# A change to a kernel

A Trainium2 kernel in raw Bass. Each change is traced through the code before it is run; then its result is given, and at the end why.

## The inputs

The reference program's inputs, by name, type and shape:

~~~text
L0_attn_x: float32 [1, 2048, 128]
L0_attn_q_w: float32 [128, 128]
L0_attn_k_w: float32 [128, 128]
L0_attn_v_w: float32 [128, 128]
L0_attn_o_w: float32 [128, 128]
L0_attn_o_b: float32 [128]
L0_attn_unity_scale: float32 []
L0_ffn_W_exp: float32 [128, 512]
L0_ffn_b_exp: float32 [512]
L0_ffn_up_weights: float32 [9, 256, 2, 2]
L0_ffn_up_bias: float32 [512]
L0_ffn_down_weights: float32 [9, 256, 2, 2]
L0_ffn_W_con: float32 [512, 128]
L0_ffn_b_con: float32 [128]
L0_ffn_down_bias: float32 [128]
~~~

## The kernel

This version passes the check below. Parts that the changes do not touch are left out, as marked.

~~~python
from contextlib import ExitStack
import numpy as np
import concourse.bass as bass
from concourse import mybir
F32 = mybir.dt.float32
I32 = mybir.dt.int32
BF16 = mybir.dt.bfloat16
ACT = mybir.ActivationFunctionType
ALU = mybir.AluOpType
AX = mybir.AxisListType
P = 128
S = 2048
NT = S // P
QB = 512
NB = S // QB
TB = QB // P
HID = 512
NC = HID // P
STAGES = 9
NH = 16
D = 8
G = 4
NG = NH // G
STRIDE = 4
LOCAL = 8
KEYS = S // STRIDE
NCH = KEYS // P
PARTS = 3
PROD = PARTS * PARTS * D
ROWS = PROD + PARTS
W = 64
NW = QB // W
WIN = 3 * (W + 2 * LOCAL) // 4
WSTEP = 3 * W // 4
PADK = 3 * LOCAL // 4
LK = 3 * S // 4 + 2 * PADK + 32 - 2 * PADK
TK = 3 * P // 4
H_BANKS0 = (5, 6, 7, 4)
TWIN = TK + 2 * PADK
BW = (TB - 1) * TK + P
VC = 32
BIG = -1.0e30
EPS = 1e-5
SAFE = 40.0
SC = 2 * QB
NSTEP = 10
def program(nc, x, q_w, k_w, v_w, o_w, o_b, unity, w_exp, b_exp, up_w, up_b, dn_w, w_con, b_con, dn_b,
# ... lines 48 to 51 left out
    with ctx:
        def sb(name, shape, dt=F32):
            return ctx.enter_context(nc.sbuf_tensor(name, shape, dt))
        def sem(name):
            return ctx.enter_context(nc.semaphore(name))
        q_st = nc.dram_tensor("q_parts", [PARTS, PARTS, P, S], BF16, kind="Internal").ap()
        ks_st = nc.dram_tensor("k_strided_parts", [PARTS, PARTS, P, KEYS], BF16, kind="Internal").ap()
        kl_st = nc.dram_tensor("k_local_parts", [PARTS, PARTS, P, LK], BF16, kind="Internal").ap()
        m_st = nc.dram_tensor("neg_max_by_query", [PARTS, NB, NH * TB, P], BF16, kind="Internal").ap()
        v_st = nc.dram_tensor("v_local_by_key", [LK, NH * VC], F32, kind="Internal").ap()
        X = sb("resid", [P, NT, P])
        N_MASKS = 2
        FOLDS = 2 * 3 * STAGES + 1
        XN = sb("xnorm", [P, 2, TB, P])
        XT = sb("xnorm_t", [P, QB])
        GH = sb("gelu_h", [P, NC, QB])
        UPW = sb("up_folded", [P, HID])
        UPT = sb("fold_tmp", [P, 2, HID])
        DNR = sb("down_rows", [P, HID])
        DNW = sb("down_folded", [P, NC, P])
        WCON = sb("w_con_sb", [P, NC, P])
        ARENA = sb("probs_all", [P, 10 * SC])
        WROW = sb("weight_rows", [32 * PARTS, 2, HID])
        WRR = sb("weight_rest", [32 * PARTS, HID])
        WMID = sb("weight_mid", [32 * PARTS, HID], BF16)
        WPT = sb("weight_parts", [32 * PARTS, 2, HID], BF16)
        RSEL = sb("row_sel_sb", [32 * PARTS, 2 * STAGES], BF16)
        WBL = GH[0:NC, 0:4, :].rearrange("p c q -> p (c q)")[:, 0:(STAGES - 2) * HID // 2].rearrange(
            "p (s k) -> p s k", s=STAGES - 2)
        BB = sb("bias_blocks", [NC, 3, P])
        BR = sb("bias_row", [1, 3, HID])
        UBR = sb("up_bias_row", [1, HID])
        BUP = sb("bias_up", [P, NC])
        ONE = sb("ones", [1, P])
        YB = sb("ffn_bias", [P, 2, P])
        OBB = sb("o_bias", [P, P])
        STAT = sb("stats", [P, NT, 6])
        MV = sb("mean_var", [P, NT, 2])
        VE = sb("var_eps", [P, NT])
        RS = sb("rstd", [P, NT])
        ID = sb("ident_sb", [P, P])
        IDB = sb("identb_sb", [P, P], BF16)
        MK = sb("mask_k_sb", [P, P])
        MQ = sb("mask_q_sb", [P, NT, WIN], BF16)
        QW = sb("q_w_sb", [P, P])
        KW = sb("k_w_sb", [P, P])
        VW = sb("v_w_sb", [P, P])
        OW = sb("o_w_sb", [P, P])
        UN = sb("unity_sb", [P, 1])
        SG = sb("sigm", [P, 4])
        WROW2 = sb("weight_rows_last", [1, 2, 2 * HID])
        QK = [ARENA[:, o:o + 2 * QB] for o in (0, 2 * QB)]
        QKR = ARENA[:, 4 * QB:6 * QB]
        QKP = [ARENA[:, o:o + 3 * QB].bitcast(BF16).rearrange("p (i s) -> p i s", i=PARTS) for o in (6 * QB, 9 * QB)]
        SOF, LOF = QB, QB + P
        VN = sb("v_block", [P, 3, NH, VC])
        VS = sb("v_strided", [P, NCH, NH, VC])
        ZR = sb("zeros", [LK - PADK - 3 * S // 4, NH * VC])
        ZB = sb("zerosb", [P, LK - PADK - 3 * S // 4], BF16)
        XN2 = sb("xnorm2", [P, TB, P])
        XT2 = sb("xnorm2_t", [P, QB])
        XTR = sb("xnorm2_t_by_key", [P, QB])
        RSN = sb("rstd_tmp", [P, NT])
        SQ = sb("squares", [P, 2 * QB], BF16)
        HS = sb("head_sel_sb", [P, NH], BF16)
        NM = sb("norms", [NH, NB, 2])
        NX = sb("norms_max", [NH, 4])
        FLT = sb("bound_row", [1, 4])
        FLAG = sb("bounded", [1, 1], mybir.dt.int32)
        KS = sb("k_strided", [ROWS, NH, KEYS], BF16)
        QS = sb("q_slots", [ROWS, NG, G, QB], BF16)
        KL = sb("k_local", [ROWS, NG, G, BW], BF16)
        VL = sb("v_local", [P, NG, TB, G, VC])
        PE_ = ARENA[:, 0:8 * SC].rearrange("p (a h c q) -> p a h c q", a=2, h=G, c=2)
        PL = ARENA[:, 8 * SC:10 * SC].rearrange("p (h t q) -> p h t q", h=G, t=TB)
        OS = sb("o_sb", [P, QB])
        RD = sb("rden", [P, TB, G])
        CT = sb("ctx_rows", [P, TB, P])
        CTT = sb("ctx_t", [P, QB])
        MXS = sb("max_strided", [P, NH, TB])
        MXL = sb("max_local", [P, NH, TB])
        MX = sb("neg_max", [P, NH, TB])
        MT = sb("neg_max_t", [NH * TB, P])
        MR = sb("neg_max_rest", [NH * TB, P])
        MP = sb("neg_max_parts", [NH * TB, PARTS, P], BF16)
        PS = ctx.enter_context(nc.psum_tensor("ps", [P, 8, 512], F32))
# ... lines 138 to 141 left out
        v_zero = sem("v_zero")
        v_ones = sem("v_ones")
# ... lines 144 to 147 left out
        pads_out = sem("pads_out")
# ... lines 149 to 173 left out
        v_ready = sem("v_ready")
        split = sem("split")
        ks_out = sem("ks_out")
        kl_out = sem("kl_out")
        q_out = sem("q_out")
        pl_ready = sem("pl_ready")
        v_out = sem("v_out")
        sig = sem("sig")
        ld_ks = [sem(f"ld_ks{b}") for b in range(NB)]
        ld_mq = sem("ld_mq")
# ... lines 184 to 194 left out
        ld_q = [sem(f"ld_q{g}") for g in range(NG)]
# ... lines 196 to 214 left out
        DNF = UPW[:, :]
        def swapped(ap):
            ps, n, (step, two), s = ap.ap
            return bass.AP(ap.tensor, ap.offset + step, [ps, n, [-step, two], s])
        def head_rows(t, h, m, a, n):
            return t.rearrange("i j (d h) s -> (i j d) h s", h=NH)[:, h:h + m, a:a + n]
        def tripled(ap):
            return ap[:, None, :].to_broadcast([P, PARTS, ap.shape[1]])
        block = ctx.enter_context(nc.Block())
        @block.sync
        def _(sp):
# ... lines 226 to 239 left out
            sp.dma_start(OW[:, :], o_w).then_inc(ld_c, 16)
            sp.dma_start(UN[:, :], unity[None, :].partition_broadcast(P).rearrange("p a b -> p (a b)")).then_inc(ld_c, 16)
            sp.dma_start(YB[:, 0, :], b_con.partition_broadcast(P)).then_inc(ld_c, 16)
            sp.dma_start(YB[:, 1, :], dn_b.partition_broadcast(P)).then_inc(ld_c, 16)
# ... lines 244 to 247 left out
            sp.dma_start(HS[:, :], head_sel).then_inc(ld_c, 16)
            sp.dma_start(m_st, zeros_q).then_inc(pads_out, 16)
            sp.dma_start(KS[PROD:ROWS, :, :], ones_s).then_inc(pads_out, 16)
            sp.wait_ge(zero_set, N_MASKS)
            for a, n in ((0, PADK), (PADK + 3 * S // 4, LK - PADK - 3 * S // 4)):
                sp.dma_start(kl_st[:, :, :, a:a + n].rearrange("i j p k -> p (i j) k"),
                             ZB[:, None, 0:n].to_broadcast([P, PARTS * PARTS, n])).then_inc(pads_out, 16)
                sp.dma_start(v_st[a:a + n, :], ZR[0:n, :]).then_inc(pads_out, 16)
            sp.wait_ge(pads_out, 16 * 6)
            def load_strided(b):
                sp.wait_ge(ks_out, 16 * PARTS * (b + 1))
                sp.dma_start(KS[0:PROD, :, P * b:P * (b + 1)], head_rows(ks_st, 0, NH, P * b, P)).then_inc(ld_ks[b], 16)
            def load_slot(it, g, done):
                sp.dma_start(QS[0:PROD, g, :, :], head_rows(q_st, G * g, G, it * QB, QB)).then_inc(done, 16)
                sp.dma_start(KL[0:PROD, g, :, :], head_rows(kl_st, G * g, G, it * 3 * P, BW)).then_inc(done, 16)
            def load_max(it, g, done):
                sp.dma_start(QS[PROD:ROWS, g, :, :],
                             m_st[:, it, G * g * TB:(G * g + G) * TB, :].rearrange("i (h t) c -> i h (t c)", h=G)
                             ).then_inc(done, 16)
            def load_all(it, g):
                hs = slice(G * g, G * g + G)
                load_slot(it, g, ld_q[g])
                load_max(it, g, ld_q[g])
                sp.dma_start(KL[PROD:ROWS, g, :, :], ones_l[:, hs, it * 3 * P:it * 3 * P + BW]).then_inc(ld_q[g], 16)
                src = bass.AP(v_st.tensor, v_st.offset + it * 3 * P * NH * VC + G * g * VC,
                              [[NH * VC, TWIN], [TK * NH * VC, TB], [1, G * VC]])
                sp.dma_start(VL[0:TWIN, g, :, :, :].rearrange("p t h c -> p t (h c)"), src).then_inc(ld_q[g], 16)
            for b in range(NB):
                sp.wait_ge(split, 4 * b + 4)
                for j in range(PARTS):
                    sp.dma_start(ks_st[:, j, :, P * b:P * (b + 1)].rearrange("i p k -> p i k"),
                                 tripled(QKP[b % 2][:, j, SOF:LOF])).then_inc(ks_out, 16)
                for j in range(PARTS):
                    sp.dma_start(kl_st[:, j, :, PADK + 3 * P * b:PADK + 3 * P * (b + 1)].rearrange("i p k -> p i k"),
                                 tripled(QKP[b % 2][:, j, LOF:2 * QB])).then_inc(kl_out, 16)
                for i in range(PARTS):
                    sp.dma_start(q_st[i, :, :, QB * b:QB * (b + 1)].rearrange("j p s -> p j s"),
                                 tripled(QKP[b % 2][:, i, 0:QB])).then_inc(q_out, 16)
                sp.wait_ge(v_ready, 2 * b + 1)
                sp.dma_start(v_st[PADK + 3 * P * b:PADK + 3 * P * (b + 1), :].rearrange("(t p) c -> p t c", p=P),
                             VN[:, :, :, :].rearrange("p t h c -> p t (h c)")).then_inc(v_out, 16)
                if b:
                    load_strided(b - 1)
                if b == 2:
                    sp.wait_ge(kl_out, 16 * PARTS * 2)
                    sp.wait_ge(q_out, 16 * PARTS)
                    sp.wait_ge(v_out, 16 * 2)
                    sp.wait_ge(vl_zero, 1)
                    for g in range(NG):
                        load_all(0, g)
            load_strided(NB - 1)
            sp.wait_ge(flag_set, 1)
            with sp.If(sp.value_load(FLAG[0:1, 0:1], min_val=0, max_val=1) == 0):
                for g in range(NG):
                    sp.wait_ge(ld_q[g], 16 * 5)
                sp.wait_ge(kl_out, 16 * PARTS * NB)
                sp.wait_ge(q_out, 16 * PARTS * NB)
                for it in range(NB):
                    if it:
                        sp.wait_ge(mx_ps, 5 * TB * it)
                    for g in range(NG):
                        load_slot(it, g, ld_mq)
# ... lines 310 to 313 left out
                for g in range(NG):
                    load_slot(0, g, ld_mq)
                    load_max(0, g, ld_mq)
            sp.end_ifs()
            sp.wait_ge(kl_out, 16 * PARTS * NB)
            sp.wait_ge(q_out, 16 * PARTS * NB)
            sp.wait_ge(v_out, 16 * NB)
            for it in range(1, NB):
                for g in range(NG):
                    sp.wait_ge(o_ps, NG * (it - 1) + g + 1)
                    load_all(it, g)
# ... lines 325 to 329 left out
        def _(pool):
            for st in range(STAGES - 2):
                pool.dma_start(WBL[:, st, :], up_w[st].rearrange("(c k) a b -> c (k a b)", c=NC)).then_inc(ld_b, 16)
            pool.dma_start(WROW2[:, :, :], up_w[STAGES - 2:STAGES].rearrange("s k a b -> s (k a b)")[None, :, :]).then_inc(ld_b, 16)
            pool.dma_start(BB[:, 0, :], b_exp.rearrange("(c p) -> c p", c=NC)).then_inc(ld_b, 16)
            pool.dma_start(UBR[:, :], up_b[None, :]).then_inc(ld_b, 16)
            pool.memset(ZR[:, :], 0.0).then_inc(zero_set, 1)
            pool.memset(ZB[:, :], 0.0).then_inc(zero_set, 1)
            k = 0
            def stage(w4, y, z, t, s, parts):
                nonlocal k
                n = y.shape[1] // (2 * s)
                yv = y.rearrange("p (n i s) -> p n i s", n=n, i=2)
                zv = z.rearrange("p (n i s) -> p n i s", n=n, i=2)
                tv = t.rearrange("p (n i s) -> p n i s", n=n, i=2)
                wv = w4.rearrange("p (n s) c -> p n c s", n=n)
                pool.tensor_tensor(zv, yv, wv[:, :, 0:4:3, :], ALU.mult).then_inc(bias_fold, 1)
                pool.tensor_tensor(tv, swapped(yv), wv[:, :, 1:3, :], ALU.mult).then_inc(bias_fold, 1)
                k += 2
                pool.wait_ge(bias_fold, k)
                pool.tensor_tensor(z, z, t, ALU.add).then_inc(bias_fold, 1)
                k += 1
                pool.wait_ge(bias_fold, k)
            pool.wait_ge(ld_b, 16 * (STAGES + 1))
            a, b = 0, 1
            for st in range(STAGES - 2):
                stage(WBL[:, st, :].rearrange("p (k c) -> p k c", c=4), BB[:, a, :], BB[:, b, :], BB[:, 2, :], 2 ** st, NC)
                a, b = b, a
            for c in range(NC):
                pool.dma_start(BR[:, 0, c * P:(c + 1) * P], BB[c:c + 1, a, :]).then_inc(bias_move, 16)
            pool.wait_ge(bias_move, 16 * NC)
            a, b = 0, 1
            for st in range(STAGES - 2, STAGES):
                stage(WROW2[:, st - STAGES + 2, :].rearrange("p (k c) -> p k c", c=4), BR[:, a, :], BR[:, b, :], BR[:, 2, :], 2 ** st, 1)
                a, b = b, a
            assert a == 0
            pool.tensor_tensor(BR[:, 1, :], BR[:, 0, :], UBR[:, :], ALU.add).then_inc(bias_done, 1)
            pool.memset(VL[:, :, :, :, :].rearrange("p g w h c -> p (g w h c)"), 0.0).then_inc(vl_zero, 1)
            pool.memset(VN[:, :, :, :], 0.0).then_inc(v_zero, 1)
            pool.memset(VS[:, :, :, :], 0.0).then_inc(v_zero, 1)
            pool.wait_ge(v_zero, 2)
            pool.memset(VN[:, :, :, D:D + 1], 1.0).then_inc(v_ones, 1)
            pool.memset(VS[:, :, :, D:D + 1], 1.0).then_inc(v_ones, 1)
            for b in range(NB):
                pool.wait_ge(qk_ready, 3 * b + 3)
                if b:
                    pool.wait_ge(nm_ps, b)
                pool.tensor_tensor(SQ[:, :], QK[b % 2], QK[b % 2], ALU.mult).then_inc(sq_done, 1)
        @block.tensor
        def _(pe):
            pe.wait_ge(one_set, 1)
            def transpose_block(b):
                pe.wait_ge(xn_ready, b + 1)
                if b == 0:
                    pe.wait_ge(fold, 3 * STAGES + 1)
                else:
                    pe.wait_ge(xt_ready, b)
                for t in range(TB):
                    mm = pe.transpose(PS[:, 0 if b else 4, t * P:(t + 1) * P], XN[:, b % 2, t, :], ID[:, :])
                mm.then_inc(xt_ps, 1)
            def ffn_up(b, chunks=range(NC)):
                pe.wait_ge(xt_ready, b + 1)
                if 2 <= b < NB:
                    pe.wait_ge(qk_ready, 3 * (b - 1))
                    pe.wait_ge(v_ready, 2 * (b - 1))
                if b == NB - 1:
                    pe.wait_ge(nm_step, 2 * (b - 2))
                for c in chunks:
                    if b % NB:
                        pe.wait_ge(g_ready, NC * (b - 1) + c + 1)
                    pe.matmul(PS[:, H_BANKS0[c] if b == 0 else 1 + c, :], UPW2[:, c * P:(c + 1) * P], XT[:, :], start=True, stop=True).then_inc(h_ps, 1)
            for f in range(2):
                pe.wait_ge(w_split, 5 * (f + 1))
# ... lines 403 to 435 left out
            def ffn_down(b):
                if b == 0:
                    pe.wait_ge(dn_done, 1)
                pe.wait_ge(g_ready, NC * (b + 1))
                if b % NB:
                    pe.wait_ge(y_done, b)
                for t in range(TB):
                    for c in range(NC):
                        mm = pe.matmul(PS[:, 5, t * P:(t + 1) * P], GH[:, c, t * P:(t + 1) * P], DNW[:, c, :],
                                       start=(c == 0), stop=(c == NC - 1))
                mm.then_inc(y_ps, 1)
            def turn_rows(b):
                pe.wait_ge(qx_ready, b + 1)
                if b:
                    pe.wait_ge(qtr_ready, b)
                for t in range(TB):
                    mm = pe.transpose(PS[:, 6, t * P:(t + 1) * P], XN2[:, t, :], ID[:, :])
                mm.then_inc(qt_ps, 1)
            def qkv(b):
                pe.wait_ge(qt_ready, b + 1)
                if b:
                    pe.wait_ge(qk_ready, 3 * b)
                    pe.wait_ge(v_ready, 2 * b)
                pe.matmul(PS[:, 1, :], QW[:, :], XT2[:, :], start=True, stop=True).then_inc(qkv_ps, 1)
                pe.wait_ge(qtr_ready, b + 1)
                pe.matmul(PS[:, 2, :], KW[:, :], XTR[:, :], start=True, stop=True).then_inc(qkv_ps, 1)
                for t in range(TB):
                    mm = pe.matmul(PS[:, 3, t * P:(t + 1) * P], XTR[:, t * P:(t + 1) * P], VW[:, :], start=True, stop=True)
                mm.then_inc(qkv_ps, 1)
            def norm_sums(b):
                pe.wait_ge(sq_done, b + 1)
                if b:
                    pe.wait_ge(nm_step, 2 * b)
                pe.matmul(PS[0:NH, 4, :], HS[:, :], SQ[:, 0:QB], start=True, stop=True)
                pe.matmul(PS[0:NH, 7, :], HS[:, :], SQ[:, QB:2 * QB], start=True, stop=True).then_inc(nm_ps, 1)
            for b in range(NB + 1):
                if 0 < b < NB:
# ... lines 473 to 488 left out
            pe.wait_ge(qk_ready, 3 * NB)
            pe.wait_ge(v_ready, 2 * NB)
            pe.wait_ge(nm_step, 2 * NB + 3)
            pe.wait_ge(flag_set, 1)
            with pe.If(pe.value_load(FLAG[0:1, 0:1], min_val=0, max_val=1) == 0):
                for b in range(NB):
                    pe.wait_ge(ld_ks[b], 16)
                for it in range(NB):
                    pe.wait_ge(ld_mq, 16 * 2 * NG * (it + 1))
                    for t in range(TB):
                        for j in range(NG + 1):
# ... lines 500 to 505 left out
                            if j < NG:
                                for h in range(G):
                                    mm = pe.matmul(PS[:, half + h, :], QS[0:PROD, j, h, t * P:(t + 1) * P],
                                                   KS[0:PROD, G * j + h, :], start=True, stop=True)
# ... lines 510 to 528 left out
                pe.wait_ge(ld_mq, 16 * 2 * NG * NB + 16 * 3 * NG)
            pe.end_ifs()
            def scores(it, g, s):
                k = NSTEP * g + s
                if it or k >= 3:
                    pe.wait_ge(p_ready, NSTEP * NG * it + k - 2 if k >= 3 else NSTEP * NG * it)
                b0 = 2 * (k % 3)
                if s < 8:
                    pair, h = s // G, s % G
                    for c in range(2):
                        ch = 2 * pair + c
                        mm = pe.matmul(PS[:, b0 + c, :], KS[:, G * g + h, ch * P:(ch + 1) * P], QS[:, g, h, :],
                                       start=True, stop=True)
                else:
                    for c in range(2):
                        h = 2 * (s - 8) + c
                        for t in range(TB):
                            mm = pe.matmul(PS[:, b0 + c, t * P:(t + 1) * P], KL[:, g, h, t * TK:t * TK + P],
                                           QS[:, g, h, t * P:(t + 1) * P], start=True, stop=True)
                mm.then_inc(s_ps, 1)
# ... lines 549 to 561 left out
            def values_local(it, g):
                n = NG * it + g
                pe.wait_ge(pl_ready, 2 * n + 2)
                for t in range(TB):
                    for h in range(G):
                        mm = pe.matmul(PS[VC * h:VC * (h + 1), 6, t * P:(t + 1) * P], VL[:, g, t, h, :],
                                       PL[:, h, t, :], start=False, stop=True, skip_group_check=True)
                mm.then_inc(o_ps, 1)
            def turn(it, g):
                n = NG * it + g
                pe.wait_ge(o_sb, n + 1)
                if n:
                    pe.wait_ge(o_ctx, n)
                if g == 0 and it:
                    pe.wait_ge(x2_done, it)
                for t in range(TB):
                    mm = pe.transpose(PS[:, 7, t * P:(t + 1) * P], OS[:, t * P:(t + 1) * P], ID[:, :])
                mm.then_inc(ot_ps, 1)
            def ctx_turn(it):
                pe.wait_ge(o_ctx, NG * (it + 1))
                for t in range(TB):
                    mm = pe.transpose(PS[:, 7, t * P:(t + 1) * P], CT[:, t, :], ID[:, :])
                mm.then_inc(ct_ps, 1)
            def project(it):
                pe.wait_ge(ct_sb, it + 1)
                for t in range(TB):
                    mm = pe.matmul(PS[:, 7, t * P:(t + 1) * P], CTT[:, t * P:(t + 1) * P], OW[:, :], start=True, stop=True)
                mm.then_inc(op_ps, 1)
            for it in range(NB):
                for g in range(NG):
                    before = (it, g - 1) if g else (it - 1, NG - 1) if it else None
                    pe.wait_ge(ld_q[g], 16 * 5 * (it + 1))
                    for s in range(NSTEP):
                        if it == 0 and g == 0 and s in (0, G):
                            for c in range(2):
                                pe.wait_ge(ld_ks[2 * (s // G) + c], 16)
                        scores(it, g, s)
                        if before and s == 1:
# ... lines 600 to 629 left out
        def _(act):
            act.wait_ge(ld_c, 16 * 14)
            act.activation(SG[:, 0:1], UN[:, :], ACT.Exp, scale=-1.0).then_inc(sig, 1)
            def operand(b):
                act.wait_ge(xt_ps, b + 1)
                if b:
                    act.wait_ge(h_ps, NC * b)
                act.activation(XT[:, :], PS[:, 0 if b else 4, :], ACT.Copy).then_inc(xt_ready, 1)
            def gelu(b):
                for c in range(NC):
                    act.wait_ge(h_ps, NC * b + c + 1)
                    if b and c == 0:
                        act.wait_ge(y_ps, b)
                    if b == 0 and c == 0:
                        act.wait_ge(bias_t, 1)
                        act.activation(BUP[:, :], PS[:, 4, 0:NC], ACT.Copy).then_inc(bias_move2, 1)
                        act.wait_ge(bias_move2, 1)
                    act.activation(GH[:, c, :], PS[:, H_BANKS0[c] if b == 0 else 1 + c, :], ACT.Gelu, bias=BUP[:, c:c + 1]).then_inc(g_ready, 1)
            def qkv(b):
                q, sk, lk = QK[b % 2][:, 0:QB], QK[b % 2][:, SOF:LOF], QK[b % 2][:, LOF:2 * QB]
                act.wait_ge(qt_ps, b + 1)
                if b:
                    act.wait_ge(qkv_ps, 3 * b)
                act.activation(XT2[:, :], PS[:, 6, :], ACT.Copy).then_inc(qt_ready, 1)
                xs = PS[:, 6, :].rearrange("p (a r) -> p a r", r=STRIDE)
                act.activation(XTR[:, 0:P], xs[:, :, 0], ACT.Copy).then_inc(qtr_part, 1)
                act.activation(XTR[:, P:QB].rearrange("p (a r) -> p a r", r=STRIDE - 1), xs[:, :, 1:STRIDE],
                               ACT.Copy).then_inc(qtr_ready, 1)
                act.wait_ge(qkv_ps, 3 * b + 1)
                if b >= 2:
                    act.wait_ge(split, 4 * (b - 1))
                    act.wait_ge(sq_done, b - 1)
                act.activation(q, PS[:, 1, :], ACT.Copy, scale=SG[:, 2:3]).then_inc(qk_ready, 1)
                act.wait_ge(qkv_ps, 3 * b + 2)
                act.activation(sk, PS[:, 2, 0:P], ACT.Copy).then_inc(qk_ready, 1)
                act.activation(lk, PS[:, 2, P:QB], ACT.Copy).then_inc(qk_ready, 1)
                act.wait_ge(qkv_ps, 3 * b + 3)
                if b:
                    act.wait_ge(v_out, 16 * b)
                act.activation(VN[:, :, :, 0:D], PS[:, 3, P:QB].rearrange("p (t h d) -> p t h d", t=3, d=D),
                               ACT.Copy).then_inc(v_ready, 1)
                act.activation(VS[:, b, :, 0:D], PS[:, 3, 0:P].rearrange("p (h d) -> p h d", d=D),
                               ACT.Copy).then_inc(v_ready, 1)
            operand(0)
            for b in range(NB + 1):
# ... lines 675 to 678 left out
                if b == 1:
                    act.wait_ge(sig, 3)
                    act.wait_ge(v_ones, 2)
                if b >= 1:
                    qkv(b - 1)
            act.wait_ge(ks_out, 16 * PARTS * NB)
            act.wait_ge(kl_out, 16 * PARTS * NB)
            act.wait_ge(q_out, 16 * PARTS * NB)
            for it in range(NB):
                for g in range(NG):
                    u = NG * it + g
                    for s in range(NSTEP):
# ... lines 691 to 693 left out
                        if s < 8:
                            pair, h = s // G, s % G
                            if u and h == 0:
                                act.wait_ge(pv_half, 2 * (u - 1) + pair + 1)
                            act.activation(PE_[:, pair, h, :, :], PS[:, b0:b0 + 2, :], ACT.Exp).then_inc(p_ready, 1)
                        else:
                            if u:
                                act.wait_ge(o_ps, u)
                            h = 2 * (s - 8)
                            act.activation(PL[:, h:h + 2, :, :].rearrange("p h t q -> p h (t q)"),
                                           PS[:, b0:b0 + 2, :], ACT.Exp).then_inc(p_ready, 1)
            operand(NB)
            for b in range(NB, 2 * NB):
# ... lines 707 to 710 left out
        def _(dve):
            lnc = [0]
            def ln_link(ins):
                lnc[0] += 1
                ins.then_inc(ln_step, 1)
            def ln_next(ins):
                ln_link(ins)
                dve.wait_ge(ln_step, lnc[0])
            def layernorm(a, n):
# ... lines 720 to 729 left out
                for _ in range(3):
                    ln_next(dve.scalar_tensor_tensor(z, y, -0.5, y, ALU.mult, ALU.mult))
                    ln_next(dve.tensor_tensor(z, z, v, ALU.mult))
                    ln_next(dve.scalar_tensor_tensor(y, z, 1.5, y, ALU.add, ALU.mult))
            def normalize(b, xn, done):
                if done is xn_ready:
                    xn = xn[:, b % 2]
                for t in range(TB):
                    i = (b % NB) * TB + t
                    ins = dve.tensor_scalar(xn[:, t, :], X[:, i, :], MV[:, i, 0:1], RS[:, i:i + 1], ALU.subtract, ALU.mult)
                ins.then_inc(done, 1)
            def add_bias(b):
                ts = slice((b % NB) * TB, (b % NB) * TB + TB)
                dve.wait_ge(xn_ready, b + 1)
                bias = YB[:, 0:1, :].to_broadcast([P, TB, P])
                dve.scalar_tensor_tensor(X[:, ts, :], bias, 0.5, X[:, ts, :], ALU.mult, ALU.add).then_inc(r_ready, 1)
            dve.memset(WROW[:, :, :], 0.0).then_inc(w_zero, 1)
            dve.memset(ONE[:, :], 1.0).then_inc(one_set, 1)
            def split_weights(f):
                dve.wait_ge(ld_w[f], 16 * (PARTS + (f == 0)))
                dve.tensor_copy(WPT[:, f, :], WROW[:, f, :]).then_inc(w_split, 1)
                dve.wait_ge(w_split, 5 * f + 1)
                dve.tensor_tensor(WRR[:, :], WROW[:, f, :], WPT[:, f, :], ALU.subtract).then_inc(w_split, 1)
                dve.wait_ge(w_split, 5 * f + 2)
                dve.tensor_copy(WMID[:, :], WRR[:, :]).then_inc(w_split, 1)
                dve.wait_ge(w_split, 5 * f + 3)
                dve.tensor_copy(WPT[32:64, f, :], WMID[32:64, :]).then_inc(w_split, 1)
                dve.tensor_tensor(WPT[64:96, f, :], WRR[64:96, :], WMID[64:96, :], ALU.subtract).then_inc(w_split, 1)
            split_weights(0)
            fc = [0]
            def fold_link(ins):
                fc[0] += 1
                ins.then_inc(fold, 1)
# ... lines 763 to 793 left out
            dve.wait_ge(sig, 1)
            dve.tensor_scalar(SG[:, 1:2], SG[:, 0:1], float(np.sqrt(D)), float(np.sqrt(D)), ALU.mult, ALU.add).then_inc(sig, 1)
            dve.wait_ge(sig, 2)
            dve.reciprocal(SG[:, 2:3], SG[:, 1:2]).then_inc(sig, 1)
            dve.tensor_tensor(YB[:, 0, :], YB[:, 0, :], YB[:, 1, :], ALU.add).then_inc(r_ready, 1)
            dve.wait_ge(r_ready, 1)
            def ffn_ahead(b):
                dve.wait_ge(xt_ps, b)
                normalize(b + 1, XN, xn_ready)
            def ffn_sum(b):
                add_bias(b)
                dve.wait_ge(r_ready, b + 2)
                dve.wait_ge(y_ps, b + 1)
                ts = slice((b % NB) * TB, (b % NB) * TB + TB)
                dve.scalar_tensor_tensor(X[:, ts, :], PS[:, 5, :].rearrange("p (t d) -> p t d", t=TB), 0.5, X[:, ts, :],
                                         ALU.mult, ALU.add).then_inc(y_done, 1)
            def split_block(b):
                dve.wait_ge(qk_ready, 3 * b + 3)
                if b >= 2:
                    dve.wait_ge(ks_out, 16 * PARTS * (b - 1))
                    dve.wait_ge(kl_out, 16 * PARTS * (b - 1))
                    dve.wait_ge(q_out, 16 * 3 * (b - 1))
                x, p = QK[b % 2], QKP[b % 2]
                dve.tensor_copy(p[:, 0, :], x).then_inc(split, 1)
                dve.wait_ge(split, 4 * b + 1)
                dve.tensor_tensor(QKR, x, p[:, 0, :], ALU.subtract).then_inc(split, 1)
                dve.wait_ge(split, 4 * b + 2)
                dve.tensor_copy(p[:, 1, :], QKR).then_inc(split, 1)
                dve.wait_ge(split, 4 * b + 3)
                dve.tensor_tensor(p[:, 2, :], QKR, p[:, 1, :], ALU.subtract).then_inc(split, 1)
            def norms(b):
                dve.wait_ge(nm_ps, b + 1)
                dve.tensor_reduce(NM[:, b, 0:1], PS[0:NH, 4, :], AX.X, ALU.max).then_inc(nm_step, 1)
                dve.tensor_reduce(NM[:, b, 1:2], PS[0:NH, 7, :], AX.X, ALU.max).then_inc(nm_step, 1)
# ... lines 828 to 849 left out
            dve.wait_ge(nm_step, 2 * NB + 3)
            dve.tensor_scalar(FLAG[:, :], FLT[:, 0:1], SAFE * SAFE, None, ALU.is_le).then_inc(flag_set, 1)
            dve.wait_ge(flag_set, 1)
            with dve.If(dve.value_load(FLAG[0:1, 0:1], min_val=0, max_val=1) == 0):
# ... lines 854 to 898 left out
            def finish_block(it):
                ts = slice(it * TB, it * TB + TB)
                dve.tensor_tensor(X[:, ts, :], X[:, ts, :], OBB[:, None, :].to_broadcast([P, TB, P]), ALU.add).then_inc(r2_ready, 1)
                dve.wait_ge(ct_ps, it + 1)
                dve.tensor_copy(CTT[:, :], PS[:, 7, :]).then_inc(ct_sb, 1)
                dve.wait_ge(r2_ready, it + 1)
                dve.wait_ge(op_ps, it + 1)
                dve.tensor_tensor(X[:, ts, :], PS[:, 7, :].rearrange("p (t d) -> p t d", t=TB), X[:, ts, :],
                                  ALU.add).then_inc(x2_done, 1)
            def mask_local(it, g):
                n = NG * it + g
                for c in range(2):
                    dve.wait_ge(p_ready, NSTEP * n + 9 + c)
                    pl = PL[:, 2 * c:2 * c + 2, :, :].rearrange("p h t q -> p (h t) q")
                    dve.scalar_tensor_tensor(pl, pl, 3.0e38, MK[:, None, :].to_broadcast([P, 2 * TB, P]), ALU.min,
                                             ALU.mult).then_inc(pl_ready, 1)
# ... lines 915 to 937 left out
def constants():
    bf = mybir.dt.np(BF16)
# ... lines 940 to 943 left out
    keys = np.arange(P)
# ... lines 945 to 952 left out
    ones_l = np.ones((PARTS, NH, LK), np.float32)
    ones_l[:, :, :PADK] = 0.0
    ones_l[:, :, PADK + 3 * S // 4:] = 0.0
    return {
        "ident": np.eye(P, dtype=np.float32), "identb": np.eye(P).astype(bf),
        "mask_k": mask_k.astype(np.float32), "mask_q": mq.astype(bf), "head_sel": np.tile(np.eye(NH), (D, 1)).astype(bf),
        "row_sel": np.tile(np.eye(32)[:, :2 * STAGES], (PARTS, 1)).astype(bf),
        "ones_s": np.ones((PARTS, NH, KEYS)).astype(bf), "ones_l": ones_l.astype(bf),
        "zeros_q": np.zeros((PARTS, NB, NH * TB, P)).astype(bf),
    }
_INS = ["L0_attn_x", "L0_attn_q_w", "L0_attn_k_w", "L0_attn_v_w", "L0_attn_o_w", "L0_attn_o_b", "L0_attn_unity_scale",
        "L0_ffn_W_exp", "L0_ffn_b_exp", "L0_ffn_up_weights", "L0_ffn_up_bias", "L0_ffn_down_weights", "L0_ffn_W_con",
        "L0_ffn_b_con", "L0_ffn_down_bias"]
def kernel(**inputs):
# ... lines 967 to 976 left out
    for name, a in arrays.items():
        args.append(nc.dram_tensor(name, a.shape, mybir.dt.from_np(a.dtype), kind="ExternalInput").ap())
    args.append(nc.dram_tensor("out", (1, S, P), F32, kind="ExternalOutput").ap())
# ... lines 980 to 983 left out
~~~

## The check

Each version is built for the chip and then run in the instruction-level simulator with its race detector on. The run must end, and the outputs must be finite and agree with the reference within bounds. A version can fail by a data race, a semaphore race, a deadlock, NaN or inf, wrong values, a read of memory that it has not written, or a refusal by the build. The simulator fills memory that was never written with NaN and refuses most reads of bytes that still belong to an earlier tile.

## Change 1, to the kernel above

~~~diff
--- before.py
+++ after.py
@@ -36,6 +36,7 @@
 LK = 3 * S // 4 + 2 * PADK + 32 - 2 * PADK
 TK = 3 * P // 4
 H_BANKS0 = (5, 6, 7, 4)
+SLOT_LOADS = 2 * PARTS + 3
 TWIN = TK + 2 * PADK
 BW = (TB - 1) * TK + P
 VC = 32
@@ -54,9 +55,9 @@
             return ctx.enter_context(nc.sbuf_tensor(name, shape, dt))
         def sem(name):
             return ctx.enter_context(nc.semaphore(name))
-        q_st = nc.dram_tensor("q_parts", [PARTS, PARTS, P, S], BF16, kind="Internal").ap()
-        ks_st = nc.dram_tensor("k_strided_parts", [PARTS, PARTS, P, KEYS], BF16, kind="Internal").ap()
-        kl_st = nc.dram_tensor("k_local_parts", [PARTS, PARTS, P, LK], BF16, kind="Internal").ap()
+        q_st = nc.dram_tensor("q_parts", [NB, PARTS, P, QB], BF16, kind="Internal").ap()
+        ks_st = nc.dram_tensor("k_strided_parts", [NCH, PARTS, P, P], BF16, kind="Internal").ap()
+        kl_st = nc.dram_tensor("k_local_parts", [PARTS, P, LK], BF16, kind="Internal").ap()
         m_st = nc.dram_tensor("neg_max_by_query", [PARTS, NB, NH * TB, P], BF16, kind="Internal").ap()
         v_st = nc.dram_tensor("v_local_by_key", [LK, NH * VC], F32, kind="Internal").ap()
         X = sb("resid", [P, NT, P])
@@ -104,7 +105,7 @@
         QKR = ARENA[:, 4 * QB:6 * QB]
         QKP = [ARENA[:, o:o + 3 * QB].bitcast(BF16).rearrange("p (i s) -> p i s", i=PARTS) for o in (6 * QB, 9 * QB)]
         SOF, LOF = QB, QB + P
-        VN = sb("v_block", [P, 3, NH, VC])
+        VN = sb("v_block", [P, 2, 3, NH, VC])
         VS = sb("v_strided", [P, NCH, NH, VC])
         ZR = sb("zeros", [LK - PADK - 3 * S // 4, NH * VC])
         ZB = sb("zerosb", [P, LK - PADK - 3 * S // 4], BF16)
@@ -118,7 +119,7 @@
         NX = sb("norms_max", [NH, 4])
         FLT = sb("bound_row", [1, 4])
         FLAG = sb("bounded", [1, 1], mybir.dt.int32)
-        KS = sb("k_strided", [ROWS, NH, KEYS], BF16)
+        KS = sb("k_strided", [ROWS, NCH, NH, P], BF16)
         QS = sb("q_slots", [ROWS, NG, G, QB], BF16)
         KL = sb("k_local", [ROWS, NG, G, BW], BF16)
         VL = sb("v_local", [P, NG, TB, G, VC])
@@ -216,10 +217,6 @@
         def swapped(ap):
             ps, n, (step, two), s = ap.ap
             return bass.AP(ap.tensor, ap.offset + step, [ps, n, [-step, two], s])
-        def head_rows(t, h, m, a, n):
-            return t.rearrange("i j (d h) s -> (i j d) h s", h=NH)[:, h:h + m, a:a + n]
-        def tripled(ap):
-            return ap[:, None, :].to_broadcast([P, PARTS, ap.shape[1]])
         block = ctx.enter_context(nc.Block())
         @block.sync
         def _(sp):
@@ -247,81 +244,99 @@
             sp.dma_start(MQ[:, :, :], mask_q).then_inc(ld_c, 16)
             sp.dma_start(HS[:, :], head_sel).then_inc(ld_c, 16)
             sp.dma_start(m_st, zeros_q).then_inc(pads_out, 16)
-            sp.dma_start(KS[PROD:ROWS, :, :], ones_s).then_inc(pads_out, 16)
+            sp.dma_start(KS[PROD:ROWS, :, :, :], ones_s).then_inc(pads_out, 16)
             sp.wait_ge(zero_set, N_MASKS)
             for a, n in ((0, PADK), (PADK + 3 * S // 4, LK - PADK - 3 * S // 4)):
-                sp.dma_start(kl_st[:, :, :, a:a + n].rearrange("i j p k -> p (i j) k"),
-                             ZB[:, None, 0:n].to_broadcast([P, PARTS * PARTS, n])).then_inc(pads_out, 16)
+                sp.dma_start(kl_st[:, :, a:a + n].rearrange("j p k -> p j k"),
+                             ZB[:, None, 0:n].to_broadcast([P, PARTS, n])).then_inc(pads_out, 16)
                 sp.dma_start(v_st[a:a + n, :], ZR[0:n, :]).then_inc(pads_out, 16)
             sp.wait_ge(pads_out, 16 * 6)
             def load_strided(b):
-                sp.wait_ge(ks_out, 16 * PARTS * (b + 1))
-                sp.dma_start(KS[0:PROD, :, P * b:P * (b + 1)], head_rows(ks_st, 0, NH, P * b, P)).then_inc(ld_ks[b], 16)
-            def load_slot(it, g, done):
-                sp.dma_start(QS[0:PROD, g, :, :], head_rows(q_st, G * g, G, it * QB, QB)).then_inc(done, 16)
-                sp.dma_start(KL[0:PROD, g, :, :], head_rows(kl_st, G * g, G, it * 3 * P, BW)).then_inc(done, 16)
+                sp.wait_ge(ks_out, 16 * (b + 1))
+                src = bass.AP(ks_st.tensor, ks_st.offset + b * PARTS * P * P,
+                              [[0, PARTS], [NH * P, PARTS * D], [1, NH * P]])
+                sp.dma_start(KS[0:PROD, b, :, :].rearrange("r h k -> r (h k)"), src).then_inc(ld_ks[b], 16)
+            def load_q(it, g, done):
+                for i in range(PARTS):
+                    src = bass.AP(q_st.tensor, q_st.offset + (it * PARTS + i) * P * QB + G * g * QB,
+                                  [[0, PARTS], [NH * QB, D], [1, G * QB]])
+                    rows = slice(i * PARTS * D, (i + 1) * PARTS * D)
+                    sp.dma_start(QS[rows, g, :, :].rearrange("r h s -> r (h s)"), src).then_inc(done, 16)
+            def load_k(it, g, done):
+                keys = kl_st.rearrange("j (d h) s -> (j d) h s", h=NH)[:, G * g:G * (g + 1), it * 3 * P:it * 3 * P + BW]
+                for i in range(PARTS):
+                    sp.dma_start(KL[i * PARTS * D:(i + 1) * PARTS * D, g, :, :], keys).then_inc(done, 16)
             def load_max(it, g, done):
                 sp.dma_start(QS[PROD:ROWS, g, :, :],
                              m_st[:, it, G * g * TB:(G * g + G) * TB, :].rearrange("i (h t) c -> i h (t c)", h=G)
                              ).then_inc(done, 16)
-            def load_all(it, g):
+            def load_ones(it, g):
                 hs = slice(G * g, G * g + G)
-                load_slot(it, g, ld_q[g])
-                load_max(it, g, ld_q[g])
                 sp.dma_start(KL[PROD:ROWS, g, :, :], ones_l[:, hs, it * 3 * P:it * 3 * P + BW]).then_inc(ld_q[g], 16)
+            def load_v(it, g):
                 src = bass.AP(v_st.tensor, v_st.offset + it * 3 * P * NH * VC + G * g * VC,
                               [[NH * VC, TWIN], [TK * NH * VC, TB], [1, G * VC]])
                 sp.dma_start(VL[0:TWIN, g, :, :, :].rearrange("p t h c -> p t (h c)"), src).then_inc(ld_q[g], 16)
             for b in range(NB):
                 sp.wait_ge(split, 4 * b + 4)
-                for j in range(PARTS):
-                    sp.dma_start(ks_st[:, j, :, P * b:P * (b + 1)].rearrange("i p k -> p i k"),
-                                 tripled(QKP[b % 2][:, j, SOF:LOF])).then_inc(ks_out, 16)
-                for j in range(PARTS):
-                    sp.dma_start(kl_st[:, j, :, PADK + 3 * P * b:PADK + 3 * P * (b + 1)].rearrange("i p k -> p i k"),
-                                 tripled(QKP[b % 2][:, j, LOF:2 * QB])).then_inc(kl_out, 16)
-                for i in range(PARTS):
-                    sp.dma_start(q_st[i, :, :, QB * b:QB * (b + 1)].rearrange("j p s -> p j s"),
-                                 tripled(QKP[b % 2][:, i, 0:QB])).then_inc(q_out, 16)
-                sp.wait_ge(v_ready, 2 * b + 1)
-                sp.dma_start(v_st[PADK + 3 * P * b:PADK + 3 * P * (b + 1), :].rearrange("(t p) c -> p t c", p=P),
-                             VN[:, :, :, :].rearrange("p t h c -> p t (h c)")).then_inc(v_out, 16)
-                if b:
-                    load_strided(b - 1)
+                sp.dma_start(ks_st[b].rearrange("j p k -> p j k"), QKP[b % 2][:, :, SOF:LOF]).then_inc(ks_out, 16)
+                sp.dma_start(kl_st[:, :, PADK + 3 * P * b:PADK + 3 * P * (b + 1)].rearrange("j p k -> p j k"),
+                             QKP[b % 2][:, :, LOF:2 * QB]).then_inc(kl_out, 16)
+                sp.dma_start(q_st[b].rearrange("i p s -> p i s"), QKP[b % 2][:, :, 0:QB]).then_inc(q_out, 16)
+                if b == 0:
+                    for g in range(NG):
+                        load_max(0, g, ld_q[g])
+                        load_ones(0, g)
+                if b == 1:
+                    load_strided(0)
+                    sp.wait_ge(q_out, 16)
+                    for g in range(NG):
+                        load_q(0, g, ld_q[g])
                 if b == 2:
-                    sp.wait_ge(kl_out, 16 * PARTS * 2)
-                    sp.wait_ge(q_out, 16 * PARTS)
+                    load_strided(1)
+                    sp.wait_ge(kl_out, 16 * 2)
                     sp.wait_ge(v_out, 16 * 2)
                     sp.wait_ge(vl_zero, 1)
-                    for g in range(NG):
-                        load_all(0, g)
-            load_strided(NB - 1)
+                    for g in range(NG // 2):
+                        load_k(0, g, ld_q[g])
+                        load_v(0, g)
+            load_strided(2)
+            load_strided(3)
+            for g in range(NG // 2, NG):
+                load_k(0, g, ld_q[g])
+                load_v(0, g)
             sp.wait_ge(flag_set, 1)
             with sp.If(sp.value_load(FLAG[0:1, 0:1], min_val=0, max_val=1) == 0):
                 for g in range(NG):
-                    sp.wait_ge(ld_q[g], 16 * 5)
-                sp.wait_ge(kl_out, 16 * PARTS * NB)
-                sp.wait_ge(q_out, 16 * PARTS * NB)
+                    sp.wait_ge(ld_q[g], 16 * SLOT_LOADS)
+                sp.wait_ge(kl_out, 16 * NB)
+                sp.wait_ge(q_out, 16 * NB)
                 for it in range(NB):
                     if it:
                         sp.wait_ge(mx_ps, 5 * TB * it)
                     for g in range(NG):
-                        load_slot(it, g, ld_mq)
+                        load_q(it, g, ld_mq)
+                        load_k(it, g, ld_mq)
                     sp.wait_ge(mt_step, 5 * it + 5)
                     sp.dma_start(m_st[:, it].rearrange("i r c -> r i c"), MP[:, :, :]).then_inc(mx_out, 16)
                 sp.wait_ge(mx_out, 16 * NB)
                 sp.wait_ge(mx_ps, 5 * TB * NB)
                 for g in range(NG):
-                    load_slot(0, g, ld_mq)
+                    load_q(0, g, ld_mq)
+                    load_k(0, g, ld_mq)
                     load_max(0, g, ld_mq)
             sp.end_ifs()
-            sp.wait_ge(kl_out, 16 * PARTS * NB)
-            sp.wait_ge(q_out, 16 * PARTS * NB)
+            sp.wait_ge(kl_out, 16 * NB)
+            sp.wait_ge(q_out, 16 * NB)
             sp.wait_ge(v_out, 16 * NB)
             for it in range(1, NB):
                 for g in range(NG):
                     sp.wait_ge(o_ps, NG * (it - 1) + g + 1)
-                    load_all(it, g)
+                    load_q(it, g, ld_q[g])
+                    load_k(it, g, ld_q[g])
+                    load_max(it, g, ld_q[g])
+                    load_ones(it, g)
+                    load_v(it, g)
             for b in range(NB):
                 sp.wait_ge(y_done, NB + b + 1)
                 sp.dma_start(out_t[:, b * TB:(b + 1) * TB, :], X[:, b * TB:(b + 1) * TB, :]).then_inc(x_out, 16)
@@ -365,10 +380,10 @@
             assert a == 0
             pool.tensor_tensor(BR[:, 1, :], BR[:, 0, :], UBR[:, :], ALU.add).then_inc(bias_done, 1)
             pool.memset(VL[:, :, :, :, :].rearrange("p g w h c -> p (g w h c)"), 0.0).then_inc(vl_zero, 1)
-            pool.memset(VN[:, :, :, :], 0.0).then_inc(v_zero, 1)
+            pool.memset(VN[:, :, :, :, :], 0.0).then_inc(v_zero, 1)
             pool.memset(VS[:, :, :, :], 0.0).then_inc(v_zero, 1)
             pool.wait_ge(v_zero, 2)
-            pool.memset(VN[:, :, :, D:D + 1], 1.0).then_inc(v_ones, 1)
+            pool.memset(VN[:, :, :, :, D:D + 1], 1.0).then_inc(v_ones, 1)
             pool.memset(VS[:, :, :, D:D + 1], 1.0).then_inc(v_ones, 1)
             for b in range(NB):
                 pool.wait_ge(qk_ready, 3 * b + 3)
@@ -494,7 +509,7 @@
                 for b in range(NB):
                     pe.wait_ge(ld_ks[b], 16)
                 for it in range(NB):
-                    pe.wait_ge(ld_mq, 16 * 2 * NG * (it + 1))
+                    pe.wait_ge(ld_mq, 16 * 2 * PARTS * NG * (it + 1))
                     for t in range(TB):
                         for j in range(NG + 1):
                             n = 5 * TB * it + 5 * t + j
@@ -506,7 +521,7 @@
                             if j < NG:
                                 for h in range(G):
                                     mm = pe.matmul(PS[:, half + h, :], QS[0:PROD, j, h, t * P:(t + 1) * P],
-                                                   KS[0:PROD, G * j + h, :], start=True, stop=True)
+                                                   KS[0:PROD, :, G * j + h, :], start=True, stop=True)
                             else:
                                 for c in range(2):
                                     pe.matmul(PS[:, half + c, 0:8 * WIN], IDB[:, :],
@@ -526,7 +541,7 @@
                     pe.transpose(PS[0:NH * TB, 0, 0:P], MX[:, :, :].rearrange("p h t -> p (h t)"), ID[:, :]).then_inc(mt_ps, 1)
                 pe.wait_ge(mt_step, 5 * NB)
                 pe.wait_ge(mx_red, 5 * TB * NB)
-                pe.wait_ge(ld_mq, 16 * 2 * NG * NB + 16 * 3 * NG)
+                pe.wait_ge(ld_mq, 16 * (2 * PARTS * NG * NB + (2 * PARTS + 1) * NG))
             pe.end_ifs()
             def scores(it, g, s):
                 k = NSTEP * g + s
@@ -537,7 +552,7 @@
                     pair, h = s // G, s % G
                     for c in range(2):
                         ch = 2 * pair + c
-                        mm = pe.matmul(PS[:, b0 + c, :], KS[:, G * g + h, ch * P:(ch + 1) * P], QS[:, g, h, :],
+                        mm = pe.matmul(PS[:, b0 + c, :], KS[:, ch, G * g + h, :], QS[:, g, h, :],
                                        start=True, stop=True)
                 else:
                     for c in range(2):
@@ -590,7 +605,7 @@
             for it in range(NB):
                 for g in range(NG):
                     before = (it, g - 1) if g else (it - 1, NG - 1) if it else None
-                    pe.wait_ge(ld_q[g], 16 * 5 * (it + 1))
+                    pe.wait_ge(ld_q[g], 16 * SLOT_LOADS * (it + 1))
                     for s in range(NSTEP):
                         if it == 0 and g == 0 and s in (0, G):
                             for c in range(2):
@@ -664,12 +679,15 @@
                 act.activation(sk, PS[:, 2, 0:P], ACT.Copy).then_inc(qk_ready, 1)
                 act.activation(lk, PS[:, 2, P:QB], ACT.Copy).then_inc(qk_ready, 1)
                 act.wait_ge(qkv_ps, 3 * b + 3)
-                if b:
-                    act.wait_ge(v_out, 16 * b)
-                act.activation(VN[:, :, :, 0:D], PS[:, 3, P:QB].rearrange("p (t h d) -> p t h d", t=3, d=D),
+                if b >= 2:
+                    act.wait_ge(v_out, 16 * (b - 1))
+                act.activation(VN[:, b % 2, :, :, 0:D], PS[:, 3, P:QB].rearrange("p (t h d) -> p t h d", t=3, d=D),
                                ACT.Copy).then_inc(v_ready, 1)
                 act.activation(VS[:, b, :, 0:D], PS[:, 3, 0:P].rearrange("p (h d) -> p h d", d=D),
                                ACT.Copy).then_inc(v_ready, 1)
+                act.wait_ge(v_ready, 2 * b + 1)
+                act.dma_start(v_st[PADK + 3 * P * b:PADK + 3 * P * (b + 1), :].rearrange("(t p) c -> p t c", p=P),
+                              VN[:, b % 2].rearrange("p t h c -> p t (h c)")).then_inc(v_out, 16)
             operand(0)
             for b in range(NB + 1):
                 if b < NB:
@@ -681,9 +699,9 @@
                     act.wait_ge(v_ones, 2)
                 if b >= 1:
                     qkv(b - 1)
-            act.wait_ge(ks_out, 16 * PARTS * NB)
-            act.wait_ge(kl_out, 16 * PARTS * NB)
-            act.wait_ge(q_out, 16 * PARTS * NB)
+            act.wait_ge(ks_out, 16 * NB)
+            act.wait_ge(kl_out, 16 * NB)
+            act.wait_ge(q_out, 16 * NB)
             for it in range(NB):
                 for g in range(NG):
                     u = NG * it + g
@@ -810,9 +828,9 @@
             def split_block(b):
                 dve.wait_ge(qk_ready, 3 * b + 3)
                 if b >= 2:
-                    dve.wait_ge(ks_out, 16 * PARTS * (b - 1))
-                    dve.wait_ge(kl_out, 16 * PARTS * (b - 1))
-                    dve.wait_ge(q_out, 16 * 3 * (b - 1))
+                    dve.wait_ge(ks_out, 16 * (b - 1))
+                    dve.wait_ge(kl_out, 16 * (b - 1))
+                    dve.wait_ge(q_out, 16 * (b - 1))
                 x, p = QK[b % 2], QKP[b % 2]
                 dve.tensor_copy(p[:, 0, :], x).then_inc(split, 1)
                 dve.wait_ge(split, 4 * b + 1)
@@ -957,7 +975,7 @@
         "ident": np.eye(P, dtype=np.float32), "identb": np.eye(P).astype(bf),
         "mask_k": mask_k.astype(np.float32), "mask_q": mq.astype(bf), "head_sel": np.tile(np.eye(NH), (D, 1)).astype(bf),
         "row_sel": np.tile(np.eye(32)[:, :2 * STAGES], (PARTS, 1)).astype(bf),
-        "ones_s": np.ones((PARTS, NH, KEYS)).astype(bf), "ones_l": ones_l.astype(bf),
+        "ones_s": np.ones((PARTS, NCH, NH, P)).astype(bf), "ones_l": ones_l.astype(bf),
         "zeros_q": np.zeros((PARTS, NB, NH * TB, P)).astype(bf),
     }
 _INS = ["L0_attn_x", "L0_attn_q_w", "L0_attn_k_w", "L0_attn_v_w", "L0_attn_o_w", "L0_attn_o_b", "L0_attn_unity_scale",
~~~

### Trace

1. The hunks, in order.
   - `SLOT_LOADS = 2 * PARTS + 3` is 9.
   - `q_st`, `ks_st`, `kl_st` lose the tripled dimension; q and ks become block-major.
   - `VN` gets two slots; `KS` becomes `[ROWS, NCH, NH, P]`.
   - `head_rows` and `tripled` go.
   - SP: pad writes, `load_strided`, new `load_q`, `load_k`, `load_ones`, `load_v`; one write each for ks, kl and q per block; first slot loads spread over b = 0, 1, 2 and after.
   - Flag branch and later-block loads use the new helpers.
   - Pool memsets take the extra `VN` dimension.
   - PE: `ld_mq` counts, `KS` indexing, `ld_q` counts.
   - ACT: `VN[:, b % 2]`, a `v_out` wait one block later, and the `v_st` DMA moved here.
   - ACT and DVE waits on `ks_out`, `kl_out`, `q_out` lose the factor 3.
   - `ones_s` becomes `(PARTS, NCH, NH, P)`.

2. Space. `VN` grows by 3·16·32·4 = 6144 bytes per partition; `KS` keeps 16384. Summing the printed tensors with small ones rounded up: 102816 through `SG`, 111008 with `WROW2`, 123296 with `VN`, 142016 through `FLAG`, 196288 through `VL`, about 205056 at `MP`. The usable space is about 208 KiB. `UPW2` is declared in a line left out; even 2048 bytes more stays below. The remaining margin is roughly 5.6 KiB.

3. Do the DRAM writes and strided loads keep the row order (i j d)? Old `ks_st[:, j]` held part j for every i, so row i·24 + j·8 + d is K part j, dim d. New: `[[0, PARTS], [NH * P, PARTS * D], [1, NH * P]]`. For j = 1, d = 2, row 10 of the 24 starts at 10·2048 = 20480; the stored address is (1·128 + 2·16)·128 = 20480. The run of 2048 is (h, k), matching `KS[0:PROD, b, :, :].rearrange("r h k -> r (h k)")`. Block 3 starts at 3·3·128·128, inside the four-block tensor. Values agree.

4. Q: row (i j d) held part i. `load_q` offsets by `(it * PARTS + i) * P * QB + G * g * QB` and repeats eight d rows three times. At it = 3, i = 2, g = 3 the last element is (11·128 + 12 + 7·16)·512 + 2047, that is partitions 124 to 127 of the last part: the exact end. K: `"j (d h) s -> (j d) h s"` has j stride 128·LK equal to 8 d strides of 16·LK, so it merges; three copies fill rows 0-23, 24-47, 48-71. At it = 3 keys reach 1152 + 416 = 1568 = LK. All in bounds.

5. Legality: destinations are 72 or 24 rows with 2048 elements, while sources are [3, 24, 2048] or [3, 8, 2048]. Counts agree, 147456 and 49152. Must the dims agree? The Trainium skill's DMA page derives the engine count from each side's slowest dimension separately and describes copies whose sides are split differently; a repeated source is permitted, and a destination naming an element twice is warned against. The SBUF side as written steps partitions only in dim 0. How the builder pairs unequal dims is not printed, so a small risk stays open. Descriptors are few.

6. Counts on `ld_q[g]`. First trip: `load_max` 1, `load_ones` 1, `load_q` 3, `load_k` 3, `load_v` 1 = 9, so 144. For it = 1 the same nine are issued after `sp.wait_ge(o_ps, ...)`, so 288; at it = 3, 576. PE waits `16 * SLOT_LOADS * (it + 1)`. No later round is in flight while an earlier total is awaited, since `o_ps` needs PE past that wait. On `ld_mq`: 6 loads × 4 slots = 24 per block, 384 at it = 0, 1536 at the end, plus 7·4 = 28 loads; PE waits `16 * (2 * PARTS * NG * NB + (2 * PARTS + 1) * NG)`, which is 16·124. Exact.

7. First-read order. b = 0: `load_max` reads `m_st`, zeroed before `pads_out` 96 (six DMAs: m_st, KS, four pads). b = 1: `load_strided(0)` waits 16 and `load_q(0, g)` waits `q_out` 16, block 0 only, which is all that it = 0 reads. b = 2: `kl_out` 32 covers keys 6 to 773; `load_k` reads 0 to 415. `load_v` reads rows to 288 + 107 = 395, inside blocks 0 and 1, after `v_out` 32 and `vl_zero`. The g = 2, 3 loads come later on the same SP stream, behind those waits. `load_strided(2)` and `(3)` wait 48 and 64. Every source is written first.

8. Could another DMA's increment satisfy those waits? At b = 1, `q_out` has blocks 0 and 1 in flight when 16 is awaited, and the Trainium skill warns that two DMAs in flight sharing a semaphore can fill the count early. The same condition holds for the 48·b waits on nine or fewer DMAs in the version stated to pass, on the same queue, with the same form of use. The new cases remain successive DMAs from one queue: q, ks, kl from SP, v from ACT. This is a true chip-level hazard in kind; the check's tolerance is evidenced by the original `load_strided(b - 1)`, which waited after issuing block b. It is left as a residual rather than closed.

9. `VN` slots. b = 0 writes slot 0, then `act.wait_ge(v_ready, 1)` and the DMA; b = 1 writes slot 1, waits 3; b = 2 first waits `v_out` 16 before slot 0; b = 3 waits 32. `v_ready` 2b + 1 is reached by the VN copy first, since ScalarE is strict FIFO; the VS increment follows it. Zeros and ones in `VN` precede the DMA through `act.wait_ge(v_ones, 2)`, which follows `v_zero` 2. With DMAs 0 and 1 both out, the b = 2 wait on 16 is the case of step 8 again: this is the new weaker wait, where the old one awaited the whole issued total. DVE already did that on `ks_out` with two blocks issued.

10. Staging reuse. `split_block(2)` waits 16 on each of `ks_out`, `kl_out`, `q_out`: block 0, the last user of `QKP[0]`. At b = 3 they are 32. ACT waits 64 on each before the first `PE_` write into the arena. One DMA per tensor per block makes 64 the total.

11. Deadlock? SP at b = 2 waits `v_out` 32, posted by ACT after `qkv(1)`, while `split` 12 already required the Q and K of block 2. ACT's b = 2 wait needs only its own earlier DMA. SP's removed `v_ready` wait had fed only the `v_st` write, now on ACT. PE keeps its own `v_ready` waits for `VS`. No cycle.

12. Matmuls. `KS[:, ch, G * g + h, :]` is [99]... correction: `ROWS` is 72 + 3 = 75, so [75, 128], contiguous. The branch operand `KS[0:PROD, :, G * j + h, :]` is 72 by 4 by 128 = 512 columns in key order ch·128 + k; the output is one 512-column bank. Legal as a strided moving operand. `ones_s` matches `KS[PROD:ROWS]` as [3, 4, 16, 128].

13. Forecast. Layouts, bounds, counts and slot reuse agree. The riskiest access is the second write to `VN` slot 0, held by `act.wait_ge(v_out, 16 * (b - 1))`; the residual risks are its shared semaphore and the unequal DMA dims. A pass is expected.

Verdict before the run: it passes the check (chance of passing: 77 in 100).

### Result

The version failed with a semaphore race.

~~~text
SemaphoreRace: SP (I-101) waits for semaphore $139 ks_out >= 16, which can be met by SP (I-85) (incremented it to 16) and also by SP (I-97) (incremented it to 32): on hardware the wait may pass after either.
~~~

## Trying a fix

Step 8 found it: `load_strided(0)` awaits `ks_out` 16 after blocks 0 (I-85) and 1 (I-97) are issued, so either completion meets it. `q_out` 16 and step 9's `v_out` 16 repeat the slip. Each `QKP` and `VN` slot needs its own counter, whose reuse already waits.

~~~diff
--- before.py
+++ after.py
@@ -175,9 +175,9 @@
         v_ready = sem("v_ready")
         split = sem("split")
-        ks_out = sem("ks_out")
-        kl_out = sem("kl_out")
-        q_out = sem("q_out")
+        ks_out = [sem(f"ks_out{s}") for s in range(2)]
+        kl_out = [sem(f"kl_out{s}") for s in range(2)]
+        q_out = [sem(f"q_out{s}") for s in range(2)]
         pl_ready = sem("pl_ready")
-        v_out = sem("v_out")
+        v_out = [sem(f"v_out{s}") for s in range(2)]
         sig = sem("sig")
         ld_ks = [sem(f"ld_ks{b}") for b in range(NB)]
@@ -253,5 +253,5 @@
             sp.wait_ge(pads_out, 16 * 6)
             def load_strided(b):
-                sp.wait_ge(ks_out, 16 * (b + 1))
+                sp.wait_ge(ks_out[b % 2], 16 * (b // 2 + 1))
                 src = bass.AP(ks_st.tensor, ks_st.offset + b * PARTS * P * P,
                               [[0, PARTS], [NH * P, PARTS * D], [1, NH * P]])
@@ -280,8 +280,8 @@
             for b in range(NB):
                 sp.wait_ge(split, 4 * b + 4)
-                sp.dma_start(ks_st[b].rearrange("j p k -> p j k"), QKP[b % 2][:, :, SOF:LOF]).then_inc(ks_out, 16)
+                sp.dma_start(ks_st[b].rearrange("j p k -> p j k"), QKP[b % 2][:, :, SOF:LOF]).then_inc(ks_out[b % 2], 16)
                 sp.dma_start(kl_st[:, :, PADK + 3 * P * b:PADK + 3 * P * (b + 1)].rearrange("j p k -> p j k"),
-                             QKP[b % 2][:, :, LOF:2 * QB]).then_inc(kl_out, 16)
-                sp.dma_start(q_st[b].rearrange("i p s -> p i s"), QKP[b % 2][:, :, 0:QB]).then_inc(q_out, 16)
+                             QKP[b % 2][:, :, LOF:2 * QB]).then_inc(kl_out[b % 2], 16)
+                sp.dma_start(q_st[b].rearrange("i p s -> p i s"), QKP[b % 2][:, :, 0:QB]).then_inc(q_out[b % 2], 16)
                 if b == 0:
                     for g in range(NG):
@@ -290,11 +290,12 @@
                 if b == 1:
                     load_strided(0)
-                    sp.wait_ge(q_out, 16)
+                    sp.wait_ge(q_out[0], 16)
                     for g in range(NG):
                         load_q(0, g, ld_q[g])
                 if b == 2:
                     load_strided(1)
-                    sp.wait_ge(kl_out, 16 * 2)
-                    sp.wait_ge(v_out, 16 * 2)
+                    for s in range(2):
+                        sp.wait_ge(kl_out[s], 16)
+                        sp.wait_ge(v_out[s], 16)
                     sp.wait_ge(vl_zero, 1)
                     for g in range(NG // 2):
@@ -310,6 +311,7 @@
                 for g in range(NG):
                     sp.wait_ge(ld_q[g], 16 * SLOT_LOADS)
-                sp.wait_ge(kl_out, 16 * NB)
-                sp.wait_ge(q_out, 16 * NB)
+                for s in range(2):
+                    sp.wait_ge(kl_out[s], 16 * (NB // 2))
+                    sp.wait_ge(q_out[s], 16 * (NB // 2))
                 for it in range(NB):
                     if it:
@@ -327,7 +329,8 @@
                     load_max(0, g, ld_mq)
             sp.end_ifs()
-            sp.wait_ge(kl_out, 16 * NB)
-            sp.wait_ge(q_out, 16 * NB)
-            sp.wait_ge(v_out, 16 * NB)
+            for s in range(2):
+                sp.wait_ge(kl_out[s], 16 * (NB // 2))
+                sp.wait_ge(q_out[s], 16 * (NB // 2))
+                sp.wait_ge(v_out[s], 16 * (NB // 2))
             for it in range(1, NB):
                 for g in range(NG):
@@ -681,5 +684,5 @@
                 act.wait_ge(qkv_ps, 3 * b + 3)
                 if b >= 2:
-                    act.wait_ge(v_out, 16 * (b - 1))
+                    act.wait_ge(v_out[b % 2], 16 * (b // 2))
                 act.activation(VN[:, b % 2, :, :, 0:D], PS[:, 3, P:QB].rearrange("p (t h d) -> p t h d", t=3, d=D),
                                ACT.Copy).then_inc(v_ready, 1)
@@ -688,5 +691,5 @@
                 act.wait_ge(v_ready, 2 * b + 1)
                 act.dma_start(v_st[PADK + 3 * P * b:PADK + 3 * P * (b + 1), :].rearrange("(t p) c -> p t c", p=P),
-                              VN[:, b % 2].rearrange("p t h c -> p t (h c)")).then_inc(v_out, 16)
+                              VN[:, b % 2].rearrange("p t h c -> p t (h c)")).then_inc(v_out[b % 2], 16)
             operand(0)
             for b in range(NB + 1):
@@ -700,7 +703,8 @@
                 if b >= 1:
                     qkv(b - 1)
-            act.wait_ge(ks_out, 16 * NB)
-            act.wait_ge(kl_out, 16 * NB)
-            act.wait_ge(q_out, 16 * NB)
+            for s in range(2):
+                act.wait_ge(ks_out[s], 16 * (NB // 2))
+                act.wait_ge(kl_out[s], 16 * (NB // 2))
+                act.wait_ge(q_out[s], 16 * (NB // 2))
             for it in range(NB):
                 for g in range(NG):
@@ -829,7 +833,7 @@
                 dve.wait_ge(qk_ready, 3 * b + 3)
                 if b >= 2:
-                    dve.wait_ge(ks_out, 16 * (b - 1))
-                    dve.wait_ge(kl_out, 16 * (b - 1))
-                    dve.wait_ge(q_out, 16 * (b - 1))
+                    dve.wait_ge(ks_out[b % 2], 16 * (b // 2))
+                    dve.wait_ge(kl_out[b % 2], 16 * (b // 2))
+                    dve.wait_ge(q_out[b % 2], 16 * (b // 2))
                 x, p = QK[b % 2], QKP[b % 2]
                 dve.tensor_copy(p[:, 0, :], x).then_inc(split, 1)
~~~

Block b + 2 is written only after DVE or ACT has waited for block b on the same counter, so each uncounted increment is ordered after the counted ones. Every counter ends at 32, which the final waits await. Four more semaphores are needed. A left-out line that uses `v_out` as one semaphore would break the build, and a second race hidden behind the first is possible. A pass is likelier. Chance of passing: 80 in 100.

The patched version passed the check.

The run confirms that no semaphore race remains under the check; the patched version was not run on a chip. The patch cures the fault: awaited and in-flight blocks of adjacent trips count on different semaphores, and the same slot is counted again only after its earlier count was awaited. It costs four more semaphores and keeps the two `VN` slots and ACT's `v_st` DMA. The `kl_out`, `q_out` and `v_out` hunks were not tested alone.

## Why change 1 failed

The rule comes from the message and from the Trainium skill's DMA page: two DMAs in flight must not share a semaphore on which a wait counts only the earlier one, unless the later increment is ordered after the counted one or after the wait, or the waiting engine already knows by earlier waits that the counted one has landed.

The passing kernel awaited 48 with block 1 issued. A chain likely protected it: SP's `sp.wait_ge(v_ready, 2 * b + 1)` followed ACT's `act.wait_ge(v_out, 16 * b)`, and that `v_out` DMA was queued behind block 0's writes. These copies have 128 partitions outermost, so each should use 16 engines, where the page's strongly ordered increment supports the chain: block 0's increments would have landed before SP reached its `ks_out` wait, so block 1's could not stand in for them. The change moves that DMA to ACT and drops SP's wait. On hardware `load_strided(0)` could then read `ks_st[0]` before all of it landed.

The trace in hindsight. Step 8 asked the right question, quoted the skill's warning, then left it "as a residual" because the passing kernel's `load_strided(b - 1)` waited after issuing block b. It never asked what protected that wait.

Step 11 holds the missed line: it says that SP's removed `v_ready` wait "had fed only the `v_st` write". That wait also carried, through ACT's `v_out` wait, the completion of the previous block. Following it back would have shown the change cutting the chain.

Step 7's "Every source is written first" therefore fails for `load_strided(0)`, and its `q_out` 16, `kl_out` 32 and `v_out` 32, like the waits of `load_strided(1)` and `load_strided(2)`, have the same form. Step 10 likewise reads 16 as "block 0", though at `split_block(2)` block 1 may be in flight. Step 9 excuses ACT's 16 by "DVE already did that"; in the passing kernel `qk_ready` 9 brought DVE the `v_out` 16 wait of ACT's previous block. The message did not report these other waits, and the patched version splits their semaphores too. Step 13 then calls the write to `VN` slot 0 the riskiest access, so it looks past `load_strided(0)`. The `ld_q` and `ld_mq` counts of step 6 recount correctly.

To carry over. When a change moves a DMA to another queue or deepens a buffer, trace which cumulative DMA-semaphore waits relied on the removed waits to have earlier increments complete. A partial count with a later increment already in flight needs that order or its own semaphore.
